# Query/key evacuation reworked: scaling in place in PSUM, the low-half subtraction moved from GPSIMD to VectorE, with the scheduler's steps, durations, block-sum split and iteration order adjusted

A Trainium2 kernel in raw Bass, reviewed for correctness before it was run.

## The reference

~~~python
import numpy as np
import jax
import jax.numpy as jnp
def _softmax(x, axis=-1):
    return jax.nn.softmax(x, axis=axis)
def _gelu(x):
    return jax.nn.gelu(x, approximate=True)
def _silu(x):
    return jax.nn.silu(x)
def _sigmoid(x):
    return jax.nn.sigmoid(x)
def _layernorm(x, axis=-1, eps=1e-05):
    m = jnp.mean(x, axis=axis, keepdims=True)
    v = jnp.var(x, axis=axis, keepdims=True)
    return (x - m) / jnp.sqrt(v + eps)
def _scatter_add(tgt, idx, src, axis=0):
    return tgt.at[idx].add(src)
def _segment_sum(src, seg, n):
    return jax.ops.segment_sum(src, seg, n)
kernel_name = 'mk_sandwich_d1_jaxref_r2_826f98'
def setup_inputs(seed: int=0):
    np.random.seed(seed)
    _w = jnp.asarray
    def _L0_attn_setup():
        import math
        import jax, jax.numpy as jnp
        import numpy as np
        N_HEAD = 16
        STEP_DIM = 4
        def _make_mask(T):
            m = jnp.tril(jnp.ones((T, T), dtype=jnp.float32))
            cols = jnp.arange(T)
            keep_col = cols % STEP_DIM != STEP_DIM - 1
            return m * keep_col[None, :].astype(jnp.float32)
        key = jax.random.key(seed)
        ks = jax.random.split(key, 9)
        B, T, C = (2, 1024, 512)
        s = 1.0 / math.sqrt(C)
        return {'x': jax.random.normal(ks[0], (B, T, C), dtype=jnp.float32), 'Wq': jax.random.normal(ks[1], (C, C), dtype=jnp.float32) * s, 'bq': jnp.zeros((C,), dtype=jnp.float32), 'Wk': jax.random.normal(ks[2], (C, C), dtype=jnp.float32) * s, 'bk': jnp.zeros((C,), dtype=jnp.float32), 'Wv': jax.random.normal(ks[3], (C, C), dtype=jnp.float32) * s, 'bv': jnp.zeros((C,), dtype=jnp.float32), 'Wp': jax.random.normal(ks[4], (C, C), dtype=jnp.float32) * s, 'bp': jnp.zeros((C,), dtype=jnp.float32)}
    _L0_attn_in = _L0_attn_setup()
    def _L0_ffn_setup():
        import jax, jax.numpy as jnp
        import numpy as np
        NUM_OPS, B, T, D = (8, 8, 256, 512)
        key = jax.random.key(seed)
        k1, k2, k3, k4 = jax.random.split(key, 4)
        x = jax.random.normal(k1, (B, T, D), dtype=jnp.float32)
        W = jax.random.normal(k2, (NUM_OPS, D, D), dtype=jnp.float32) * 0.02
        b = jnp.zeros((NUM_OPS, D), dtype=jnp.float32)
        logits = 0.001 * jax.random.normal(k3, (NUM_OPS,), dtype=jnp.float32)
        u = jax.random.uniform(k4, (NUM_OPS,), dtype=jnp.float32, minval=1e-06, maxval=1.0 - 1e-06)
        return {'x': x, 'W': W, 'b': b, 'logits': logits, 'u': u}
    _L0_ffn_in = _L0_ffn_setup()
    _d = {'L0_attn_x': _L0_attn_in['x'], 'L0_attn_Wq': _L0_attn_in['Wq'], 'L0_attn_bq': _L0_attn_in['bq'], 'L0_attn_Wk': _L0_attn_in['Wk'], 'L0_attn_bk': _L0_attn_in['bk'], 'L0_attn_Wv': _L0_attn_in['Wv'], 'L0_attn_bv': _L0_attn_in['bv'], 'L0_attn_Wp': _L0_attn_in['Wp'], 'L0_attn_bp': _L0_attn_in['bp'], 'L0_ffn_W': _L0_ffn_in['W'], 'L0_ffn_b': _L0_ffn_in['b'], 'L0_ffn_logits': _L0_ffn_in['logits'], 'L0_ffn_u': _L0_ffn_in['u']}
    _x0 = _d['L0_attn_x']
    _d['L0_attn_x'] = jax.random.normal(jax.random.fold_in(jax.random.key(seed), 1), (4, 2048, 512), dtype=_x0.dtype)
    del _x0
    return _d
def reference(L0_attn_x, L0_attn_Wq, L0_attn_bq, L0_attn_Wk, L0_attn_bk, L0_attn_Wv, L0_attn_bv, L0_attn_Wp, L0_attn_bp, L0_ffn_W, L0_ffn_b, L0_ffn_logits, L0_ffn_u):
    def _L0_attn_ref(x, Wq, bq, Wk, bk, Wv, bv, Wp, bp):
        import math
        import jax, jax.numpy as jnp
        import numpy as np
        N_HEAD = 16
        STEP_DIM = 4
        def _make_mask(T):
            m = jnp.tril(jnp.ones((T, T), dtype=jnp.float32))
            cols = jnp.arange(T)
            keep_col = cols % STEP_DIM != STEP_DIM - 1
            return m * keep_col[None, :].astype(jnp.float32)
        B, T, C = x.shape
        H = N_HEAD
        D = C // H
        def heads(y):
            return y.reshape(B, T, H, D).transpose(0, 2, 1, 3)
        q = heads(x @ Wq + bq)
        k = heads(x @ Wk + bk)
        v = heads(x @ Wv + bv)
        att = jnp.einsum('bhtd,bhsd->bhts', q, k) * (1.0 / math.sqrt(D))
        mask = _make_mask(T)
        att = jnp.where(mask[None, None, :, :] == 0, -jnp.inf, att)
        att = jax.nn.softmax(att, axis=-1)
        y = jnp.einsum('bhts,bhsd->bhtd', att, v)
        y = y.transpose(0, 2, 1, 3).reshape(B, T, C)
        return y @ Wp + bp
    def _L0_ffn_ref(x, W, b, logits, u):
        import jax, jax.numpy as jnp
        import numpy as np
        NUM_OPS, B, T, D = (8, 8, 256, 512)
        gumbel = -jnp.log(-jnp.log(u))
        idx = jnp.argmax(jax.nn.log_softmax(logits) + gumbel)
        out = jnp.einsum('btd,de->bte', x, W[idx]) + b[idx]
        return out
    x = L0_attn_x
    x = x + _layernorm(_L0_attn_ref(_layernorm(x, axis=-1), L0_attn_Wq, L0_attn_bq, L0_attn_Wk, L0_attn_bk, L0_attn_Wv, L0_attn_bv, L0_attn_Wp, L0_attn_bp), axis=-1)
    x = x + _layernorm(_L0_ffn_ref(_layernorm(x, axis=-1), L0_ffn_W, L0_ffn_b, L0_ffn_logits, L0_ffn_u), axis=-1)
    return x
_drawn_inputs = setup_inputs
def setup_inputs(seed=0):
    import zlib
    import numpy as np
    out = dict(_drawn_inputs(seed))
    spreads = {'L0_attn_bq': (0.0, 0.1),
     'L0_attn_bk': (0.0, 0.1),
     'L0_attn_bv': (0.0, 0.1),
     'L0_attn_bp': (0.0, 0.1),
     'L0_ffn_b': (0.0, 0.1)}
    factors = {}
    for name, (base, spread) in spreads.items():
        noise = np.random.default_rng([zlib.crc32(name.encode()), seed]).standard_normal(out[name].shape)
        drawn = base * np.exp(spread * noise) if base else spread * noise
        out[name] = jnp.asarray(drawn.astype(out[name].dtype))
    for name, factor in factors.items():
        out[name] = (out[name] * factor).astype(out[name].dtype)
    return out
~~~

## The kernel before

This version passed the check below.

Parts that the change does not touch are left out, as marked.

~~~python
import concourse.bass as bass
from concourse import mybir
from contextlib import ExitStack
def chunks(w):
    out, at = [], 0
    while w - at > 512:
        n = min(512, w - at - 96)
        out.append((at, n))
        at += n
    out.append((at, w - at))
    return out
def most_chunks(j):
    return max(len(chunks(384 * j + 96 * (r + 1))) for r in range(4))
def width(j, sb):
    return (512, 512, 344, 176)[max(sb - 3 * j + 1, 0)]
def p_blocks(NB, NJ):
    buf, first, before, held = {}, {}, {}, {}
    ring = [0, 1, 2, 3]
    for u in range(NB * NJ):
        for g in range(4):
            for sb in range(3 * (u % NJ) + 3):
                now = buf[u, g, sb] = ring.pop(0)
# ... lines 23 to 31 left out
class Order:
    LONG = ((15, 20, 26, 27), (40, 40, 31, 35), (51, 51, 41, 42), (63, 57, 46, 58))
    AHEAD, QK, ROW, V, FINISH, EACH = 45, 25, 30, 25, 12, 6
    SWITCH = 100
    LAG = {"pe": 150, "act": 250, "dve": 220, "gp": 200, "sp": 2600, "hbm": 0}
    ENGINES = "pe", "act", "dve", "gp", "sp", "hbm"
    ROUNDS, WINDOWS = 6, (20000, 30000, 45000, 60000)
    BANKS = 8
    TOGETHER, PATIENCE = 2, 0
    EXP = 0.833, 52
    MOST = {"psX": 2, "psW": 2, "psP": 4, "psM": 3, "psS": 4, "psO": 2, "psU": 2, "psH": 2}
    TURNS = {"open": 1, "SC2": 1, "QKH": 2, "XP0": 1, "XP1": 1, "XTF": 2, "MHL": 1, "MROW": 1,
             "XR": 3, "SC": 1}
    MASKED = (False,) * 4
    NARROW = (True,) * 4
    BATCH, QUADS = True, 2
    ONPE = (0, 4, 6, 7)
    def on_pe(self, u, g, sb):
        return sb >= self.ONPE[u % self.NJ]
    def narrow_added(self, u, g):
        return self.NARROW[u % self.NJ]
    def added(self, u, g):
        j = u % self.NJ
# ... lines 55 to 81 left out
    def __init__(self, NB, NJ):
# ... lines 83 to 88 left out
        for u in range(self.NU):
            self.front(u)
            self.attend(u)
            self.finish(u)
        self.users = {key: [] for key in self.steps}
        for key, (_, _, needs, _) in self.steps.items():
            for n in set(needs):
                self.users[n].append(key)
        plans = []
        for window in self.WINDOWS:
            self.rank = {key: step[0] for key, step in self.steps.items()}
            for n in range(self.ROUNDS):
                self.patience = self.PATIENCE * (n > 0)
# ... lines 102 to 109 left out
        self.pe, self.act, self.dve, self.gp, self.sp, self.hbm = (lists[e] for e in self.ENGINES)
    def add(self, engine, rank, ns, name, needs=(), takes=()):
        self.steps[engine, *name] = (rank, ns, needs, takes)
    def us(self, s):
# ... lines 114 to 121 left out
    def startup(self):
# ... lines 123 to 160 left out
        for n in range(2):
            add("dve", 0.5 + 0.2 * n, 5600, ("fold", 2, n), [("dve", "fold", 2, 0) if n else ("dve", "fold", 1), ("dve", "wlow", 3 + n), ("dve", "scales", 1 + n)])
    def moments(self, k, u, r, rank, after):
        if k % 2:
            self.add("dve", rank, 620, ("bias", k, u, r), after + [("dve", "fold", 2, k // 2)])
# ... lines 166 to 180 left out
    def half(self, k, u, r):
        if k == 1:
            return r if u == 0 else 0
        return r % 2 if u == self.NU - 1 else 1
    def turn(self, k, u, r, rank, after, before=()):
        add = self.add
        ring = self.half(k, u, r)
        add("act", rank, 520, ("cast", k, u, r), after, [(f"XP{ring}", ("sp", "turn", k, u, r))] if ring < 2 else [])
        add("gp", rank, 1115, ("low", k, u, r), [("act", "cast", k, u, r)])
        add("sp", rank, 1250, ("turn", k, u, r), [("gp", "low", k, u, r), *before],
            [("XTF", ("pe", "proj", ("f", u, r), 3))] if k == 2 else [])
    def emptying(self, job):
        return ("dve", "join", 1 if job[0] == "p" else 3, *job[1:]) if job[0] in "pf" else ("act", "evac", job)
    def project(self, job, rank, n, ns, needs):
        early = job[0] == "p" and job[1] == self.NU - 1
        for kt in range(4):
            before = [("pe", "proj", job, kt - 1)] if kt else needs
            self.add("pe", rank, 3 * n / 2.4 + 10, ("proj", job, kt),
                     before + [("gp", "olow", job[1], kt)] * early,
                     [] if kt else [("psP" if job[0] in "pf" else "psW", self.emptying(job))] + [("open", ("pe", "proj", job, 3))] * (not early))
        if job[0] in "pf":
            return
        self.add("act", rank, ns, ("evac", job), [("pe", "proj", job, 3)],
                 [("SC2", ("gp", "rest", job))] if job[0] in "qk" else [])
    def front(self, u):
        add, NJ, j = self.add, self.NJ, u % self.NJ
        s = 4 * u
        used = [("pe", "proj", job, 3) for job in self.users(u - 1)] if u else []
        for r in range(4):
            at = self.place(self.peaks_at(s), -self.QK - self.ROW + self.EACH * r) if u else -95 + r
# ... lines 211 to 214 left out
        for mt in range(4):
            for which in "kq":
                job = (which, u, mt)
                at = self.place(self.peaks_at(s + mt), -self.QK + 5 * (which == "q"))
                if u == 0:
                    at = s + mt - 2 + (0.1 if which == "q" else 0)
                n = 384 if which == "k" else 512
                old = u - 1 if which == "q" or j == 0 else u - 1 - j
                used = [("pe", "score", old, mt, 3 * (old % NJ) + 2, a) for a in range(4) if old >= 0]
                self.project(job, at, n, 575 if which == "k" else 890,
                             turned + used + [("dve", "wlow", 0 if which == "q" else 1, mt)])
                add("act", at, 420 if which == "k" else 540, ("high", job), [("act", "evac", job)], [("QKH", ("sp", "spread", job))])
                add("gp", at, 870 if which == "k" else 1110, ("rest", job), [("act", "high", job)])
                add("sp", at, 1950, ("spread", job), [("gp", "rest", job)])
        for a in range(3):
            self.project(("v", u, a), self.place(s, -self.V + 6 * a), 512, 590, turned + [("dve", "wlow", 2)]
                         + [("dve", "fold", 2, min(u - 1, 1))] * (u > 0) + ([("pe", "pv", u // NJ * NJ - 1, 3, 3 * j + 2)] if u >= NJ else []))
    @staticmethod
    def users(u):
        return [(w, u, m) for w in "kq" for m in range(4)] + [("v", u, a) for a in range(3)]
# ... lines 235 to 319 left out
            self.moments(2, u, r, at, [("dve", "join", 1, u, r)])
            self.turn(2, u, r, at, [(self.normer(2, u), "norm", 2, u, r)])
            self.project(("f", u, r), at, 512, 590, [("sp", "turn", 2, u, r), ("dve", "wlow", 4)])
            self.moments(3, u, r, at, [("pe", "proj", ("f", u, r), 3)])
            add("sp", at, 650, ("store", u, r), [("dve", "join", 3, u, r)])
    def run(self):
        left = {key: len(set(step[2])) for key, step in self.steps.items()}
        lists = {e: [] for e in self.ENGINES}
        ready = {e: [] for e in lists}
        for key, n in left.items():
            if not n:
                ready[key[0]].append((self.rank[key], key))
        for x in ready.values():
# ... lines 333 to 392 left out
    def backwards(self, window):
# ... lines 394 to 413 left out
        while True:
            for e in self.ENGINES:
                if not free[e]:
                    continue
                for at, (_, key) in sorted(enumerate(ready[e]),
                                           key=lambda x: e == "pe" and tiled and x[1][1][1] not in ("pv", "sum")):
                    takes = taken.get(key, ())
                    if all(used[t] < most[t] and (t not in self.MOST or banks < self.BANKS) for t in takes):
# ... lines 422 to 426 left out
                        if e == "pe" and tiled != (key[1] in ("pv", "sum")):
                            ns += self.SWITCH
                            tiled = not tiled
                        free[e] = False
                        starts[key] = now + ns
                        events.append((now + ns, "free", key))
                        for n in set(self.steps[key][2]):
                            events.append((now + ns + (self.LAG[n[0]] if n[0] != e else 0), "used", n))
                        for t, until in self.steps[key][3]:
                            events.append((now + ns + self.LAG[until[0]], "empty", t))
                        break
            if not events:
                break
# ... lines 440 to 455 left out
class Lean:
    def __init__(self, e):
        self.e, self.seen = e, {}
    def wait_ge(self, sem, value):
        if self.seen.get(sem.name, 0) < value:
            self.e.wait_ge(sem, value)
            self.seen[sem.name] = value
def sandwich_block(nc, x, Wq, Wk, Wv, bias, Wp, bp, Wf, bf, logits, uni, cf, cb, out):
# ... lines 464 to 468 left out
    ALU = mybir.AluOpType
    ACT = mybir.ActivationFunctionType
    AX = mybir.AxisListType
    RMAX = bass.bass_isa.ReduceOp.max
    NB, T, C = x.shape
    H, D = 16, 32
    NJ = T // 512
    NU = NB * NJ
    MW = 176
    T0 = (0, 168, 336)
    EPS = 1e-5
    XS = 256.0
    SM = float(2.0 ** 15)
    ctx = ExitStack()
    with ctx:
        def sb(name, shape, dt):
            return ctx.enter_context(nc.sbuf_tensor(name, shape, dt))
        WH = sb("WH", [128, 5, 4, 512], F16)
        WL = sb("WL", [128, 5, 4, 512], F16)
        KST = sb("KST", [128, H, 384 * NJ], F16)
        QST = sb("QST", [128, H, 512], F16)
        V = sb("V", [128, 3 * NJ, 512], F32)
        XB = sb("XB", [128, 4, 512], F32)
        XT = sb("XT", [128, 8, 512], F16)
        XTH, XTL = XT[:, 0:4, :], XT[:, 4:8, :]
        XP = sb("XP", [128, 2, 2, 512], F16)
        XF = sb("XF", [128, 2, 8, 128], F16)
        QKH = sb("QKH", [128, 2, 512], F16)
        QKL = sb("QKL", [128, 2, 512], F16)
        SC = sb("SC", [128, 3, 512], F32)
        RS = sb("RS", [128, 16], F32)
        P = sb("P", [128, 4, 4, 512], F32)
        OTH = sb("OTH", [128, 4, 512], F16)
        OTL = sb("OTL", [128, 4, 512], F16)
        YX = sb("YX", [128, 3, 512], F32)
        XR = sb("XR", [128, 3, 512], F32)
        BR = sb("BR", [128, 2, 512], F32)
        CM = sb("CM", [128, 2, 4], F32)
        IDF = YX[:, 1, 256:384]
        ON8 = YX[0:8, 1, 384:512]
        CB = sb("CB", [128, 128 + 512 + 3 * MW], BF16)
        ONES = sb("ONES", [128, 32], F32)
        MP = sb("MP", [128, 2 * 16 * sum(most_chunks(j) for j in range(1, NJ))], F32)
        MHL = sb("MHL", [128, 128], F16)
        MROW = sb("MROW", [128, 128], F16)
        SQ = sb("SQ", [128, 2, 4], F32)
        STA = sb("STA", [128, 2, 4, 6], F32)
        MV = sb("MV", [128, 2, 4, 2], F32)
        RR = sb("RR", [128, 4, 2, 4], F32)
        NHALF = sb("NHALF", [128, 4], F32)
        NM = sb("NM", [128, 2, 2, 4], F32)
        BIA = sb("BIA", [128, 3, 4], F32)
        BIS = sb("BIS", [128, 2, 4], F32)
        WM = sb("WM", [128, 8], F32)
        WMA = sb("WMA", [128, 8], F32)
        TINY = sb("TINY", [128, 16], F32)
        RC, EC, BM, EX, BD, SS = (TINY[:, c] for c in (slice(0, 2), slice(2, 4), slice(4, 6), slice(6, 8), slice(8, 11), slice(11, 14)))
        WX, WARM = TINY[0:8, 14:15], TINY[:, 15:16]
        WD = sb("WD", [8, 8], F32)
        PW = sb("PW", [128, 8], F32)
        SW = sb("SW", [128, 8], F32)
        CO = sb("CO", [128, 8], F32)
        G8 = XR[0:1, 0, 0:80].rearrange("p (k n) -> p k n", n=8)
        GI = XR[0:1, 1, 0:8].bitcast(U32)
        g8 = lambda k: G8[0:1, k, :]
        IDB = CB[:, 0:128]
        MASKM = CB[:, 128:640]
        MASKT = [CB[:, 640 + MW * i:640 + MW * (i + 1)] for i in range(3)]
        stage = [P[:, 0, :, :], P[:, 1, :, :], P[:, 2, :, :], V[:, 3:7, :], V[:, 7:11, :]]
        BVB = YX[:, 2, :].rearrange("p (k n) -> p k n", k=4)
        BP, BF = BR[:, 0, :], BR[:, 1, :]
        acc = ctx.enter_context(nc.psum_tensor("acc", [128, 8, 512], F32))
        order = Order(NB, NJ)
        def sem(name):
            return ctx.enter_context(nc.semaphore(name))
        p_x, p_w, p_m, p_qk, p_pv, p_u = (sem(n) for n in ("p_x", "p_w", "p_m", "p_qk", "p_pv", "p_u"))
        a_p, a_w, a_n, a_c, a_h, a_e, a_o, a_s, a_q, a_v, a_z = (
            sem(n) for n in ("a_p", "a_w", "a_n", "a_c", "a_h", "a_e", "a_o", "a_s", "a_q", "a_v", "a_z"))
        v_p, v_c, v_w, v_f, v_ln, v_n, v_m, v_s, v_o, v_t, v_j, v_z, v_k, v_b = (
            sem(n) for n in ("v_p", "v_c", "v_w", "v_f", "v_ln", "v_n", "v_m", "v_s", "v_o", "v_t", "v_j", "v_z", "v_k", "v_b"))
        g_k, g_ln, g_p, g_q, g_s, g_o = (sem(n) for n in ("g_k", "g_ln", "g_p", "g_q", "g_s", "g_o"))
        d_k, d_cf, d_cb, d_lg, d_lu, d_b, d_bp, d_bf = (
            sem(n) for n in ("d_k", "d_cf", "d_cb", "d_lg", "d_lu", "d_b", "d_bp", "d_bf"))
        d_w = [sem(f"d_w{n}") for n in range(5)]
        d_x = [sem(f"d_x{r}") for r in range(4)]
        d_r = [sem(f"d_r{i}") for i in range(3)]
        d_o = [sem(f"d_o{i}") for i in range(4)]
# ... lines 556 to 560 left out
        PARTS = (((0, 126, 0), (126, 2, 126)), ((0, 1, 128), (1, 126, 129), (127, 1, 255)),
                 ((0, 2, 256), (2, 126, 258)), ((0, 128, None),))
        WMC = ((slice(0, 2), slice(2, 4), slice(0, 4)), (slice(4, 6), slice(6, 7), slice(4, 7)),
               (slice(7, 8), None, slice(7, 8)))
        READY, FOLDED = 6, (7, 12)
        BIAS = 16
        def counted(steps, signals):
            total, value = {}, {}
            for s in steps:
                name, n = signals(s)
                if n:
                    total[name] = total.get(name, 0) + n
                    value[s] = total[name]
            return value
        PE = counted(order.pe, lambda s: {
            "proj": ("w", int(s[0] == "proj" and s[2] == 3)), "fold": ("w", 1), "allmax": ("x", 1), "allspread": ("x", 1), "peak": ("m", 1),
            "score": ("qk", 1), "pv": ("pv", 1), "sum": ("u", 1)}[s[0]])
        AC = counted(order.act, lambda s: ({"q": ("q", 2), "k": ("q", 1), "v": ("v", 1)}[s[1][0]] if s[0] == "evac" else
                                           {"load_b": (None, 0), "choose": ("p", 4), "whigh": ("w", 1), "exp": ("e", 1),
                                            "ohigh": ("o", 1), "square": ("s", 1), "high": ("h", 1), "cast": ("c", 1), "norm": ("n", 2), "centre": ("z", 4)}[s[0]]))
        DV = counted(order.dve, lambda s: {
            "choose": ("p", 4 if s[-1] else 2), "consts": ("c", 6), "wmax": ("p", 1), "bmax": ("p", 3),
            "allmax": ("p", 2), "scales": ("p", (16, 12, 6)[s[-1]] if s[0] == "scales" else 0), "wlow": ("w", 1),
            "fold": ("f", 5 if s[0] == "fold" and len(s) > 2 else 1), "join": ("j", 1), "centre": ("z", 2), "stats": ("ln", 1 if s[0] == "stats" and s[1] % 2 else 4), "bias": ("b", 1), "norm": ("n", 1),
            "peak": ("m", 1), "peaks": ("m", 3), "mask": ("k", 1), "add": ("s", 1), "invert": ("o", 3), "out": ("t", 1)}[s[0]])
        GP = counted(order.gp, lambda s: {
            "kconst": ("k", 1), "rstd": ("ln", 1), "low": ("p", 1), "rest": ("q", 1), "add": ("s", 1),
            "olow": ("o", 1)}[s[0]])
        staged = max(DV[s] for s in (("wlow", 0, 3), ("wlow", 1, 3), ("wlow", 2)))
        q_job = [s[1] for s in order.act if s[0] == "high"]
        q_slot = {s: n for n, s in enumerate(q_job)}
        t_was, held = {}, {}
        for s in order.act:
# ... lines 594 to 599 left out
        p_buf, p_acc, p_prev = p_blocks(NB, NJ)
        def bank(*step):
            return acc[:, order.bank[step], :]
        def emptied(engine, *step):
            if step[0] == "invert":
                return v_o, DV[step] - 2
            if engine == "dve":
                return {"peak": v_m, "peaks": v_m, "fold": v_f, "allmax": v_p, "scales": v_p, "out": v_t, "join": v_j}[step[0]], DV[step]
            if step[0] == "evac":
                return {"q": a_q, "k": a_q, "v": a_v}[step[1][0]], AC[step]
            return a_e, AC[step]
        def maxima(u, g):
            n = most_chunks(u % NJ)
            if u % NJ == 0:
                return maxima(u + NJ - 1, g)[:, :, :, 0:1]
            at = 32 * sum(most_chunks(j) for j in range(1, u % NJ)) + 16 * n * (g % 2)
            return MP[:, at:at + 16 * n].rearrange("p (r a c) -> p r a c", r=4, a=4)
        def halves(k, u, r):
            n = order.half(k, u, r)
            return XP[:, n, :, :] if n < 2 else XF[:, n - 2, :, :].rearrange("p (l k) n -> p l (k n)", l=2)
        def yx(u, r):
            n = 4 * u + r
            return YX[:, n % 3, :] if n < 4 * NU - 1 else XR[:, 0, :]
        def resid(u, r):
            return XR[:, (4 * u + r) % 3, :] if u < NU - 1 else XB[:, r, :]
        def resid_in(u, r):
            n = 4 * u + r
# ... lines 627 to 655 left out
        def _(e):
# ... lines 657 to 660 left out
            for s in order.sp:
# ... lines 662 to 676 left out
                elif kind == "turn":
# ... lines 678 to 683 left out
                    else:
                        n = f_slot[k, u, r]
                        if n > 1:
                            sp.wait_ge(p_w, PE["proj", ("f", *f_job[n - 2][1:]), 3])
                        else:
                            sp.wait_ge(*turned(1, 0, 2 + n))
# ... lines 690 to 706 left out
                elif kind == "kcopy":
                    sp.wait_ge(g_k, 1)
                    for j in range(1, NJ):
                        e.dma_start(KST[96:98, :, 384 * j:384 * j + 384], KST[96:98, :, 0:384]).then_inc(d_k, 16)
                elif kind == "spread":
                    which, u, mt = s[1]
                    j, i = u % NJ, q_slot[s[1]] % 2
                    sp.wait_ge(g_q, GP["rest", s[1]])
                    old = u - 1 if which == "q" or j == 0 else u - 1 - j
                    if old >= 0:
                        sp.wait_ge(p_qk, scored(old, mt))
                    rows_ = ((QKH, 0), (QKL, 32), (QKH, 64)) if which == "k" else ((QKH, 0), (QKH, 32), (QKL, 64))
                    for src, p0 in rows_:
                        if which == "k":
# ... lines 721 to 724 left out
                elif kind == "shift":
                    u, g = s[1:]
                    sp.wait_ge(*turned_m(u, g))
                    sp.wait_ge(v_c, READY)
                    if u:
                        sp.wait_ge(p_qk, scored(u - 1, g))
                    for l in range(2):
                        e.dma_start(QST[96 + l:97 + l, 4 * g:4 * g + 4, :], MROW[16 * l:16 * l + 16, :]).then_inc(d_m[g], 16)
                elif kind == "turn_m":
                    u, g = s[1:]
                    n = 4 * u + g
                    sp.wait_ge(v_m, DV["peaks", u, g])
                    if n:
                        sp.wait_ge(d_m[(n - 1) % 4], 32 * ((n - 1) // 4 + 1))
                    e.dma_start_transpose(MROW[:, :].rearrange("p (o n) -> p o n", o=1), MHL[:, :]).then_inc(d_h, 16)
                elif kind == "load_r":
                    u, r = s[1:]
                    n = 4 * u + r
                    if u == NU - 1:
                        sp.wait_ge(g_p, GP["low", 1, u, r])
                    else:
                        sp.wait_ge(d_o[n % 3], 16 * (n // 3))
                    e.dma_start(resid(u, r), rows(x, u, r)).then_inc(resid_in(u, r)[0], 16)
                elif kind == "store":
                    u, r = s[1:]
                    sp.wait_ge(v_j, DV["join", 3, u, r])
                    e.dma_start(rows(out, u, r), resid(u, r)).then_inc(d_o[(4 * u + r) % 3 if u < NU - 1 else 3], 16)
            for i in range(3):
                sp.wait_ge(d_o[i], 16 * len(range(i, 4 * NU - 4, 3)))
            sp.wait_ge(d_o[3], 64)
            for g in range(4):
                sp.wait_ge(d_m[g], 32 * NU)
        @block.gpsimd
        def _(e):
            gp = Lean(e)
            for s in order.gp:
                kind = s[0]
                if kind == "kconst":
                    e.memset(KST[96:98, :, 0:384], SM).then_inc(g_k, 1)
                    gp.wait_ge(g_k, 1)
                elif kind == "rstd":
                    k, u, r = s[1:]
                    gp.wait_ge(v_c, READY)
                    r0, r1 = order.batch(k, u, r)
                    gp.wait_ge(v_ln, max(DV["stats", k, u, i] for i in range(r0, r1)) - (k + 1) % 2)
                    e.tensor_tensor(RR[:, k, 1, r0:r1], RR[:, k, 0, r0:r1], NHALF[:, 0:r1 - r0], ALU.pow).then_inc(g_ln, 1)
                elif kind == "low":
                    k, u, r = s[1:]
                    gp.wait_ge(*normed(0 if k == 1 else 2, u, r))
                    gp.wait_ge(a_c, AC["cast", k, u, r])
                    src = XB[:, r, :] if k == 1 else resid(u, r)
                    half = halves(k, u, r)
                    e.tensor_tensor(half[:, 1, :], src, half[:, 0, :], ALU.subtract).then_inc(g_p, 1)
                elif kind == "rest":
                    job = s[1]
                    i, n = q_slot[job] % 2, 384 if job[0] == "k" else 512
                    gp.wait_ge(a_h, AC["high", job])
                    e.tensor_tensor(QKL[:, i, 0:n], SC[:, 2, 0:n], QKH[:, i, 0:n], ALU.subtract).then_inc(g_q, 1)
                elif kind == "add":
                    u, g, sb_, a0 = s[1:]
                    j, n = u % NJ, order.added_heads(u, g, sb_, a0)
                    buf, acc, h = p_buf[u, g, sb_], p_acc[u, g], slice(a0, a0 + n)
                    t0 = T0[sb_ - 3 * j] if sb_ >= 3 * j else 0
                    gp.wait_ge(*made(u, g, sb_, a0, n))
                    gp.wait_ge(p_pv, PE["pv", u, g, 0])
                    at = order.added(u, g).index(sb_)
                    if at:
                        for a in range(a0, a0 + n):
                            gp.wait_ge(*summed(u, g, order.added(u, g)[at - 1], a))
                    e.tensor_tensor(P[:, acc, h, t0:512], P[:, acc, h, t0:512], P[:, buf, h, t0:512], ALU.add).then_inc(g_s, 1)
                elif kind == "olow":
                    u, g = s[1:]
                    gp.wait_ge(a_o, AC["ohigh", u, g])
                    e.tensor_tensor(OTL[:, g, :], SC[:, 1, :], OTH[:, g, :], ALU.subtract).then_inc(g_o, 1)
        @block.scalar
        def _(e):
            ac = Lean(e)
            factor = None
            for s in order.act:
                kind = s[0]
                if kind == "load_b":
                    e.dma_start(IDF, cf).then_inc(d_cf, 16)
                    e.dma_start(BIA[:, :, :], bias).then_inc(d_b, 16)
                    e.dma_start(g8(0), logits[None, :]).then_inc(d_lg, 16)
                    e.dma_start(g8(1), uni[None, :]).then_inc(d_lu, 16)
                    ac.wait_ge(v_c, 1)
                    e.activation(WARM[:, :], ONES[:, 0:1], ACT.Identity)
                elif kind == "choose":
# ... lines 813 to 826 left out
                elif kind == "whigh":
                    n = s[1]
                    ac.wait_ge(v_p, DV["scales", (0, 0, 1, 1, 2)[n]] - (11, 11, 7, 7, 1)[n])
                    if n < 2:
                        c = slice(128 * s[2], 128 * s[2] + 128)
                        e.activation(WH[:, n, :, c],
                                     stage[n][:, :, c], ACT.Copy,
                                     scale=SW[:, n:n + 1]).then_inc(a_w, 1)
                    else:
                        e.activation(WH[:, n, :, :].rearrange("p k n -> p (k n)"), stage[n].rearrange("p k n -> p (k n)"),
                                     ACT.Copy, scale=SW[:, n:n + 1]).then_inc(a_w, 1)
                elif kind == "norm":
                    k, u, r = s[1:]
                    i, o = rows_of(k, u, r)
                    ac.wait_ge(v_ln, DV["stats", k, u, r])
                    ac.wait_ge(*scaled(k, u, r))
                    e.activation(NM[:, k // 2, 1, r:r + 1], NM[:, k // 2, 0, r:r + 1], ACT.Copy, scale=RR[:, k, 1, r:r + 1]
                                 ).then_inc(a_n, 1)
                    ac.wait_ge(a_n, AC[s] - 1)
                    e.activation(o, i, ACT.Identity, bias=NM[:, k // 2, 1, r:r + 1], scale=RR[:, k, 1, r:r + 1]).then_inc(a_n, 1)
                elif kind == "cast":
                    k, u, r = s[1:]
                    ac.wait_ge(*normed(0 if k == 1 else 2, u, r))
                    if t_was[k, u, r]:
                        ac.wait_ge(*turned(*t_was[k, u, r]))
                    e.activation(halves(k, u, r)[:, 0, :], XB[:, r, :] if k == 1 else resid(u, r), ACT.Copy).then_inc(a_c, 1)
                elif kind == "evac":
                    job = s[1]
                    name, u, i = job
                    ps = bank("proj", job, 0)
                    ac.wait_ge(p_w, PE["proj", job, 3])
                    if name in "qk":
                        which, n = int(name == "k"), 384 if name == "k" else 512
                        at = q_slot[job]
                        if at:
                            ac.wait_ge(g_q, GP["rest", q_job[at - 1]])
                        if which:
                            e.activation(SC[:, 2, 0:n], ps[:, 0:n], ACT.Identity, bias=BIS[:, 1, i:i + 1],
                                         scale=CO[:, 1:2]).then_inc(a_q, 1)
                        else:
                            v4 = SC[:, 2, :].rearrange("p (g f) -> p g f", f=4)
                            e.activation(v4[:, :, 0:3], ps[:, 0:384].rearrange("p (g f) -> p g f", f=3), ACT.Identity,
                                         bias=BIS[:, 0, i:i + 1], scale=CO[:, 0:1]).then_inc(a_q, 1)
                            e.activation(v4[:, :, 3:4], ps[:, 384:512].rearrange("p (g f) -> p g f", f=1), ACT.Identity,
                                         bias=BIS[:, 0, i:i + 1], scale=CO[:, 0:1]).then_inc(a_q, 1)
                    else:
                        if u:
                            ac.wait_ge(v_f, FOLDED[min(u - 1, 1)])
                        if u >= NJ:
                            ac.wait_ge(p_pv, PE["pv", u // NJ * NJ - 1, 3, 3 * (u % NJ) + 2])
                        e.activation(V[:, 3 * (u % NJ) + i, :], ps, ACT.Copy, scale=CO[:, 2:3]).then_inc(a_v, 1)
                elif kind == "high":
                    job = s[1]
                    at, n = q_slot[job], 384 if job[0] == "k" else 512
                    ac.wait_ge(a_q, AC["evac", job])
                    if at > 1:
                        was, wu, wm = q_job[at - 2]
                        ac.wait_ge(d_qk[was][wm], 48 * (wu + 1))
                    e.activation(QKH[:, at % 2, 0:n], SC[:, 2, 0:n], ACT.Copy).then_inc(a_h, 1)
                elif kind == "square":
                    k, u, r = s[1:]
                    job = ("p" if k == 1 else "f", u, r)
                    ac.wait_ge(v_b, DV["bias", k, u, r])
                    if u:
                        ac.wait_ge(v_ln, DV["stats", k, u - 1, r])
                    if k == 1:
                        n = 4 * u + r
                        if n == 4 * NU - 1:
                            ac.wait_ge(d_o[0], 16 * len(range(0, 4 * NU - 4, 3)))
                        elif n > 2:
                            ac.wait_ge(v_j, DV["join", 3, *divmod(n - 3, 4)])
                    else:
                        ac.wait_ge(g_p, GP["low", 2, u, r])
                    e.activation(yx(u, r) if k == 1 else resid(u, r), bank("proj", job, 0), ACT.Square, scale=512.0 ** -0.5,
                                 accum_out=SQ[:, k // 2, r:r + 1]).then_inc(a_s, 1)
                elif kind == "exp":
# ... lines 903 to 905 left out
                    if factor is None:
                        ac.wait_ge(v_p, DV["scales", 0])
                        factor = e.alloc_register("factor")
                        e.reg_load(factor, EX[0:1, 1:2].bitcast(I32))
                    if order.masked_by_dve(u, sb_):
                        ac.wait_ge(v_k, DV["mask", u, g, sb_, a])
                    else:
                        ac.wait_ge(p_qk, PE[step])
                    was = p_prev.get((u, g, sb_))
                    if was:
# ... lines 916 to 933 left out
        def _(e):
# ... lines 935 to 937 left out
            for s in order.dve:
# ... lines 939 to 946 left out
                elif kind == "choose" and s[1] == 0:
# ... lines 948 to 950 left out
                    dv.wait_ge(v_p, at + 1)
                    e.tensor_scalar(g8(4), g8(0), G8[0:1, 3, 0:1], None, ALU.subtract, ALU.bypass).then_inc(v_p, 1)
                elif kind == "choose":
                    at = DV[s] - 4
                    dv.wait_ge(a_p, 4)
                    e.tensor_scalar(g8(7), g8(4), G8[0:1, 6, 1:2], None, ALU.subtract, ALU.bypass).then_inc(v_p, 1)
                    dv.wait_ge(v_p, at + 1)
                    e.tensor_tensor(g8(7), g8(7), g8(2), ALU.subtract).then_inc(v_p, 1)
                    dv.wait_ge(v_p, at + 2)
                    e.max(g8(8), g8(7)).then_inc(v_p, 1)
                    dv.wait_ge(v_p, at + 3)
                    e.max_index(GI[0:1, :], g8(8), g8(7)).then_inc(v_p, 1)
                elif kind == "stats":
                    k, u, r = s[1:]
                    if k % 2:
                        dv.wait_ge(a_s, AC["square", k, u, r])
                        dv.wait_ge(v_f, FOLDED[k // 2])
                        e.tensor_scalar(RR[:, k, 0, r:r + 1], SQ[:, k // 2, r:r + 1], EC[:, k // 2:k // 2 + 1], None,
                                        ALU.add, ALU.bypass).then_inc(v_ln, 1)
                        continue
                    if k == 0:
                        dv.wait_ge(d_x[r], 16 * len(PARTS[r]) * (u + 1))
                    else:
                        dv.wait_ge(v_j, DV["join", 1, u, r])
                    at = DV[s] - 4
                    e.bn_stats(STA[:, k // 2, r, :], rows_of(k, u, r)[0]).then_inc(v_ln, 1)
                    dv.wait_ge(v_ln, at + 1)
                    e.bn_aggr(MV[:, k // 2, r, :], STA[:, k // 2, r, :]).then_inc(v_ln, 1)
                    dv.wait_ge(v_ln, at + 2)
                    e.tensor_scalar(RR[:, k, 0, r:r + 1], MV[:, k // 2, r, 1:2], EPS, XS ** -2, ALU.add, ALU.mult).then_inc(v_ln, 1)
                    e.tensor_scalar(NM[:, k // 2, 0, r:r + 1], MV[:, k // 2, r, 0:1], -1.0, None, ALU.mult, ALU.bypass).then_inc(v_ln, 1)
                elif kind == "bias":
                    k, u, r = s[1:]
                    job = ("p" if k == 1 else "f", u, r)
                    dv.wait_ge(p_w, PE["proj", job, 3])
                    dv.wait_ge(v_f, FOLDED[k // 2])
                    e.tensor_tensor(bank("proj", job, 0), bank("proj", job, 0), BR[:, k // 2, :], ALU.add).then_inc(v_b, 1)
                elif kind == "norm":
                    k, u, r = s[1:]
                    i, o = rows_of(k, u, r)
                    dv.wait_ge(*scaled(k, u, r))
                    e.tensor_scalar(o, i, MV[:, k // 2, r, 0:1], RR[:, k, 1, r:r + 1], ALU.subtract, ALU.mult).then_inc(v_n, 1)
                elif kind == "join":
                    k, u, r = s[1:]
                    n = 4 * u + r
                    dv.wait_ge(*scaled(k, u, r))
                    dv.wait_ge(a_s, AC["square", k, u, r])
                    if k == 1:
                        dv.wait_ge(*resid_in(u, r))
                        if n == 4 * NU - 1:
                            dv.wait_ge(d_o[0], 16 * len(range(0, 4 * NU - 4, 3)))
                        elif n > 2:
                            dv.wait_ge(v_j, DV["join", 3, *divmod(n - 3, 4)])
                    else:
                        dv.wait_ge(g_p, GP["low", 2, u, r])
                    o, other = (yx(u, r), resid(u, r)) if k == 1 else (resid(u, r), yx(u, r))
                    e.scalar_tensor_tensor(out=o, in0=bank("proj", ("p" if k == 1 else "f", u, r), 0),
                                           scalar=RR[:, k, 1, r:r + 1], in1=other, op0=ALU.mult, op1=ALU.add).then_inc(v_j, 1)
                elif kind == "centre":
                    n = s[1]
# ... lines 1011 to 1311 left out
_INS = ['L0_attn_x', 'L0_attn_Wq', 'L0_attn_Wk', 'L0_attn_Wv', 'bias', 'L0_attn_Wp', 'L0_attn_bp', 'L0_ffn_W',
        'L0_ffn_b', 'L0_ffn_logits', 'L0_ffn_u']
def kernel(**inputs):
# ... lines 1315 to 1321 left out
    def give(name, a):
        arrays[f"in_{name}_dram"] = a
        args.append(nc.dram_tensor(f"in_{name}_dram", a.shape, _mybir.dt.from_np(a.dtype), kind="ExternalInput").ap())
# ... lines 1325 to 1333 left out
    BIG = -1.0e38
# ... lines 1335 to 1345 left out
    args.append(nc.dram_tensor("out_0_dram", shape, _mybir.dt.float32, kind="ExternalOutput").ap())
# ... lines 1347 to 1350 left out
~~~

## The change

The Q and K projections are scaled and biased in place in their PSUM bank. The fp16 high half is cast straight from that bank, and the fp16 remainder is taken by VectorE from the same bank. This drops one SBUF staging row and its one-deep turn, and takes a two-input operation off the slow GPSIMD engine. The freed GPSIMD time goes to more block additions through `ONPE = (0, 4, 7, 8)`. Ordered dictionaries replace sets so that the generated schedule is the same on every build.

~~~diff
--- before.py
+++ after.py
@@ -39,14 +39,14 @@
     BANKS = 8
     TOGETHER, PATIENCE = 2, 0
     EXP = 0.833, 52
     MOST = {"psX": 2, "psW": 2, "psP": 4, "psM": 3, "psS": 4, "psO": 2, "psU": 2, "psH": 2}
-    TURNS = {"open": 1, "SC2": 1, "QKH": 2, "XP0": 1, "XP1": 1, "XTF": 2, "MHL": 1, "MROW": 1,
+    TURNS = {"open": 1, "QKH": 2, "XP0": 1, "XP1": 1, "XTF": 2, "MHL": 1, "MROW": 1,
              "XR": 3, "SC": 1}
     MASKED = (False,) * 4
     NARROW = (True,) * 4
     BATCH, QUADS = True, 2
-    ONPE = (0, 4, 6, 7)
+    ONPE = (0, 4, 7, 8)
     def on_pe(self, u, g, sb):
         return sb >= self.ONPE[u % self.NJ]
     def narrow_added(self, u, g):
         return self.NARROW[u % self.NJ]
@@ -91,9 +91,9 @@
             self.attend(u)
             self.finish(u)
         self.users = {key: [] for key in self.steps}
         for key, (_, _, needs, _) in self.steps.items():
-            for n in set(needs):
+            for n in dict.fromkeys(needs):
                 self.users[n].append(key)
         plans = []
         for window in self.WINDOWS:
             self.rank = {key: step[0] for key, step in self.steps.items()}
@@ -189,9 +189,11 @@
         add("gp", rank, 1115, ("low", k, u, r), [("act", "cast", k, u, r)])
         add("sp", rank, 1250, ("turn", k, u, r), [("gp", "low", k, u, r), *before],
             [("XTF", ("pe", "proj", ("f", u, r), 3))] if k == 2 else [])
     def emptying(self, job):
-        return ("dve", "join", 1 if job[0] == "p" else 3, *job[1:]) if job[0] in "pf" else ("act", "evac", job)
+        if job[0] == "v":
+            return "act", "evac", job
+        return ("dve", "join", 1 if job[0] == "p" else 3, *job[1:]) if job[0] in "pf" else ("dve", "rest", job)
     def project(self, job, rank, n, ns, needs):
         early = job[0] == "p" and job[1] == self.NU - 1
         for kt in range(4):
             before = [("pe", "proj", job, kt - 1)] if kt else needs
@@ -199,10 +201,9 @@
                      before + [("gp", "olow", job[1], kt)] * early,
                      [] if kt else [("psP" if job[0] in "pf" else "psW", self.emptying(job))] + [("open", ("pe", "proj", job, 3))] * (not early))
         if job[0] in "pf":
             return
-        self.add("act", rank, ns, ("evac", job), [("pe", "proj", job, 3)],
-                 [("SC2", ("gp", "rest", job))] if job[0] in "qk" else [])
+        self.add("act", rank, ns, ("evac", job), [("pe", "proj", job, 3)])
     def front(self, u):
         add, NJ, j = self.add, self.NJ, u % self.NJ
         s = 4 * u
         used = [("pe", "proj", job, 3) for job in self.users(u - 1)] if u else []
@@ -220,13 +221,13 @@
                     at = s + mt - 2 + (0.1 if which == "q" else 0)
                 n = 384 if which == "k" else 512
                 old = u - 1 if which == "q" or j == 0 else u - 1 - j
                 used = [("pe", "score", old, mt, 3 * (old % NJ) + 2, a) for a in range(4) if old >= 0]
-                self.project(job, at, n, 575 if which == "k" else 890,
+                self.project(job, at, n, 555 if which == "k" else 662,
                              turned + used + [("dve", "wlow", 0 if which == "q" else 1, mt)])
-                add("act", at, 420 if which == "k" else 540, ("high", job), [("act", "evac", job)], [("QKH", ("sp", "spread", job))])
-                add("gp", at, 870 if which == "k" else 1110, ("rest", job), [("act", "high", job)])
-                add("sp", at, 1950, ("spread", job), [("gp", "rest", job)])
+                add("act", at, 420 if which == "k" else 620, ("high", job), [("act", "evac", job)], [("QKH", ("sp", "spread", job))])
+                add("dve", at, 475 if which == "k" else 680, ("rest", job), [("act", "high", job)])
+                add("sp", at, 1950, ("spread", job), [("dve", "rest", job)])
         for a in range(3):
             self.project(("v", u, a), self.place(s, -self.V + 6 * a), 512, 590, turned + [("dve", "wlow", 2)]
                          + [("dve", "fold", 2, min(u - 1, 1))] * (u > 0) + ([("pe", "pv", u // NJ * NJ - 1, 3, 3 * j + 2)] if u >= NJ else []))
     @staticmethod
@@ -322,9 +323,9 @@
             self.project(("f", u, r), at, 512, 590, [("sp", "turn", 2, u, r), ("dve", "wlow", 4)])
             self.moments(3, u, r, at, [("pe", "proj", ("f", u, r), 3)])
             add("sp", at, 650, ("store", u, r), [("dve", "join", 3, u, r)])
     def run(self):
-        left = {key: len(set(step[2])) for key, step in self.steps.items()}
+        left = {key: len(dict.fromkeys(step[2])) for key, step in self.steps.items()}
         lists = {e: [] for e in self.ENGINES}
         ready = {e: [] for e in lists}
         for key, n in left.items():
             if not n:
@@ -429,9 +430,9 @@
                             tiled = not tiled
                         free[e] = False
                         starts[key] = now + ns
                         events.append((now + ns, "free", key))
-                        for n in set(self.steps[key][2]):
+                        for n in dict.fromkeys(self.steps[key][2]):
                             events.append((now + ns + (self.LAG[n[0]] if n[0] != e else 0), "used", n))
                         for t, until in self.steps[key][3]:
                             events.append((now + ns + self.LAG[until[0]], "empty", t))
                         break
@@ -494,9 +495,9 @@
         XP = sb("XP", [128, 2, 2, 512], F16)
         XF = sb("XF", [128, 2, 8, 128], F16)
         QKH = sb("QKH", [128, 2, 512], F16)
         QKL = sb("QKL", [128, 2, 512], F16)
-        SC = sb("SC", [128, 3, 512], F32)
+        SC = sb("SC", [128, 2, 512], F32)
         RS = sb("RS", [128, 16], F32)
         P = sb("P", [128, 4, 4, 512], F32)
         OTH = sb("OTH", [128, 4, 512], F16)
         OTL = sb("OTL", [128, 4, 512], F16)
@@ -543,11 +544,11 @@
             return ctx.enter_context(nc.semaphore(name))
         p_x, p_w, p_m, p_qk, p_pv, p_u = (sem(n) for n in ("p_x", "p_w", "p_m", "p_qk", "p_pv", "p_u"))
         a_p, a_w, a_n, a_c, a_h, a_e, a_o, a_s, a_q, a_v, a_z = (
             sem(n) for n in ("a_p", "a_w", "a_n", "a_c", "a_h", "a_e", "a_o", "a_s", "a_q", "a_v", "a_z"))
-        v_p, v_c, v_w, v_f, v_ln, v_n, v_m, v_s, v_o, v_t, v_j, v_z, v_k, v_b = (
-            sem(n) for n in ("v_p", "v_c", "v_w", "v_f", "v_ln", "v_n", "v_m", "v_s", "v_o", "v_t", "v_j", "v_z", "v_k", "v_b"))
-        g_k, g_ln, g_p, g_q, g_s, g_o = (sem(n) for n in ("g_k", "g_ln", "g_p", "g_q", "g_s", "g_o"))
+        v_p, v_c, v_w, v_f, v_ln, v_n, v_m, v_s, v_o, v_t, v_j, v_z, v_k, v_b, v_q = (
+            sem(n) for n in ("v_p", "v_c", "v_w", "v_f", "v_ln", "v_n", "v_m", "v_s", "v_o", "v_t", "v_j", "v_z", "v_k", "v_b", "v_q"))
+        g_k, g_ln, g_p, g_s, g_o = (sem(n) for n in ("g_k", "g_ln", "g_p", "g_s", "g_o"))
         d_k, d_cf, d_cb, d_lg, d_lu, d_b, d_bp, d_bf = (
             sem(n) for n in ("d_k", "d_cf", "d_cb", "d_lg", "d_lu", "d_b", "d_bp", "d_bf"))
         d_w = [sem(f"d_w{n}") for n in range(5)]
         d_x = [sem(f"d_x{r}") for r in range(4)]
@@ -574,18 +575,18 @@
             return value
         PE = counted(order.pe, lambda s: {
             "proj": ("w", int(s[0] == "proj" and s[2] == 3)), "fold": ("w", 1), "allmax": ("x", 1), "allspread": ("x", 1), "peak": ("m", 1),
             "score": ("qk", 1), "pv": ("pv", 1), "sum": ("u", 1)}[s[0]])
-        AC = counted(order.act, lambda s: ({"q": ("q", 2), "k": ("q", 1), "v": ("v", 1)}[s[1][0]] if s[0] == "evac" else
+        AC = counted(order.act, lambda s: ({"q": ("q", 1), "k": ("q", 1), "v": ("v", 1)}[s[1][0]] if s[0] == "evac" else
                                            {"load_b": (None, 0), "choose": ("p", 4), "whigh": ("w", 1), "exp": ("e", 1),
-                                            "ohigh": ("o", 1), "square": ("s", 1), "high": ("h", 1), "cast": ("c", 1), "norm": ("n", 2), "centre": ("z", 4)}[s[0]]))
+                                            "ohigh": ("o", 1), "square": ("s", 1), "high": ("h", 2 if s[0] == "high" and s[1][0] == "q" else 1), "cast": ("c", 1), "norm": ("n", 2), "centre": ("z", 4)}[s[0]]))
         DV = counted(order.dve, lambda s: {
             "choose": ("p", 4 if s[-1] else 2), "consts": ("c", 6), "wmax": ("p", 1), "bmax": ("p", 3),
             "allmax": ("p", 2), "scales": ("p", (16, 12, 6)[s[-1]] if s[0] == "scales" else 0), "wlow": ("w", 1),
-            "fold": ("f", 5 if s[0] == "fold" and len(s) > 2 else 1), "join": ("j", 1), "centre": ("z", 2), "stats": ("ln", 1 if s[0] == "stats" and s[1] % 2 else 4), "bias": ("b", 1), "norm": ("n", 1),
+            "fold": ("f", 5 if s[0] == "fold" and len(s) > 2 else 1), "join": ("j", 1), "centre": ("z", 2), "stats": ("ln", 1 if s[0] == "stats" and s[1] % 2 else 4), "bias": ("b", 1), "rest": ("q", 2 if s[0] == "rest" and s[1][0] == "q" else 1), "norm": ("n", 1),
             "peak": ("m", 1), "peaks": ("m", 3), "mask": ("k", 1), "add": ("s", 1), "invert": ("o", 3), "out": ("t", 1)}[s[0]])
         GP = counted(order.gp, lambda s: {
-            "kconst": ("k", 1), "rstd": ("ln", 1), "low": ("p", 1), "rest": ("q", 1), "add": ("s", 1),
+            "kconst": ("k", 1), "rstd": ("ln", 1), "low": ("p", 1), "add": ("s", 1),
             "olow": ("o", 1)}[s[0]])
         staged = max(DV[s] for s in (("wlow", 0, 3), ("wlow", 1, 3), ("wlow", 2)))
         q_job = [s[1] for s in order.act if s[0] == "high"]
         q_slot = {s: n for n, s in enumerate(q_job)}
@@ -603,9 +604,9 @@
         def emptied(engine, *step):
             if step[0] == "invert":
                 return v_o, DV[step] - 2
             if engine == "dve":
-                return {"peak": v_m, "peaks": v_m, "fold": v_f, "allmax": v_p, "scales": v_p, "out": v_t, "join": v_j}[step[0]], DV[step]
+                return {"peak": v_m, "peaks": v_m, "fold": v_f, "allmax": v_p, "scales": v_p, "out": v_t, "join": v_j, "rest": v_q}[step[0]], DV[step]
             if step[0] == "evac":
                 return {"q": a_q, "k": a_q, "v": a_v}[step[1][0]], AC[step]
             return a_e, AC[step]
         def maxima(u, g):
@@ -616,8 +617,14 @@
             return MP[:, at:at + 16 * n].rearrange("p (r a c) -> p r a c", r=4, a=4)
         def halves(k, u, r):
             n = order.half(k, u, r)
             return XP[:, n, :, :] if n < 2 else XF[:, n - 2, :, :].rearrange("p (l k) n -> p l (k n)", l=2)
+        def parts(t, job):
+            i = q_slot[job] % 2
+            if job[0] == "k":
+                return [(t[:, i, 0:384].rearrange("p (g f) -> p g f", f=3), slice(0, 384))]
+            v4 = t[:, i, :].rearrange("p (g f) -> p g f", f=4)
+            return [(v4[:, :, 0:3], slice(0, 384)), (v4[:, :, 3:4], slice(384, 512))]
         def yx(u, r):
             n = 4 * u + r
             return YX[:, n % 3, :] if n < 4 * NU - 1 else XR[:, 0, :]
         def resid(u, r):
@@ -710,9 +717,9 @@
                         e.dma_start(KST[96:98, :, 384 * j:384 * j + 384], KST[96:98, :, 0:384]).then_inc(d_k, 16)
                 elif kind == "spread":
                     which, u, mt = s[1]
                     j, i = u % NJ, q_slot[s[1]] % 2
-                    sp.wait_ge(g_q, GP["rest", s[1]])
+                    sp.wait_ge(v_q, DV["rest", s[1]])
                     old = u - 1 if which == "q" or j == 0 else u - 1 - j
                     if old >= 0:
                         sp.wait_ge(p_qk, scored(old, mt))
                     rows_ = ((QKH, 0), (QKL, 32), (QKH, 64)) if which == "k" else ((QKH, 0), (QKH, 32), (QKL, 64))
@@ -774,13 +781,8 @@
                     gp.wait_ge(a_c, AC["cast", k, u, r])
                     src = XB[:, r, :] if k == 1 else resid(u, r)
                     half = halves(k, u, r)
                     e.tensor_tensor(half[:, 1, :], src, half[:, 0, :], ALU.subtract).then_inc(g_p, 1)
-                elif kind == "rest":
-                    job = s[1]
-                    i, n = q_slot[job] % 2, 384 if job[0] == "k" else 512
-                    gp.wait_ge(a_h, AC["high", job])
-                    e.tensor_tensor(QKL[:, i, 0:n], SC[:, 2, 0:n], QKH[:, i, 0:n], ALU.subtract).then_inc(g_q, 1)
                 elif kind == "add":
                     u, g, sb_, a0 = s[1:]
                     j, n = u % NJ, order.added_heads(u, g, sb_, a0)
                     buf, acc, h = p_buf[u, g, sb_], p_acc[u, g], slice(a0, a0 + n)
@@ -856,34 +858,26 @@
                     ps = bank("proj", job, 0)
                     ac.wait_ge(p_w, PE["proj", job, 3])
                     if name in "qk":
                         which, n = int(name == "k"), 384 if name == "k" else 512
-                        at = q_slot[job]
-                        if at:
-                            ac.wait_ge(g_q, GP["rest", q_job[at - 1]])
-                        if which:
-                            e.activation(SC[:, 2, 0:n], ps[:, 0:n], ACT.Identity, bias=BIS[:, 1, i:i + 1],
-                                         scale=CO[:, 1:2]).then_inc(a_q, 1)
-                        else:
-                            v4 = SC[:, 2, :].rearrange("p (g f) -> p g f", f=4)
-                            e.activation(v4[:, :, 0:3], ps[:, 0:384].rearrange("p (g f) -> p g f", f=3), ACT.Identity,
-                                         bias=BIS[:, 0, i:i + 1], scale=CO[:, 0:1]).then_inc(a_q, 1)
-                            e.activation(v4[:, :, 3:4], ps[:, 384:512].rearrange("p (g f) -> p g f", f=1), ACT.Identity,
-                                         bias=BIS[:, 0, i:i + 1], scale=CO[:, 0:1]).then_inc(a_q, 1)
+                        e.activation(ps[:, 0:n], ps[:, 0:n], ACT.Identity, bias=BIS[:, which, i:i + 1],
+                                     scale=CO[:, which:which + 1]).then_inc(a_q, 1)
                     else:
                         if u:
                             ac.wait_ge(v_f, FOLDED[min(u - 1, 1)])
                         if u >= NJ:
                             ac.wait_ge(p_pv, PE["pv", u // NJ * NJ - 1, 3, 3 * (u % NJ) + 2])
                         e.activation(V[:, 3 * (u % NJ) + i, :], ps, ACT.Copy, scale=CO[:, 2:3]).then_inc(a_v, 1)
                 elif kind == "high":
                     job = s[1]
-                    at, n = q_slot[job], 384 if job[0] == "k" else 512
+                    at = q_slot[job]
                     ac.wait_ge(a_q, AC["evac", job])
                     if at > 1:
                         was, wu, wm = q_job[at - 2]
                         ac.wait_ge(d_qk[was][wm], 48 * (wu + 1))
-                    e.activation(QKH[:, at % 2, 0:n], SC[:, 2, 0:n], ACT.Copy).then_inc(a_h, 1)
+                    for o, c in parts(QKH, job):
+                        e.activation(o, bank("proj", job, 0)[:, c].rearrange("p (g f) -> p g f", f=o.shape[2]), ACT.Copy
+                                     ).then_inc(a_h, 1)
                 elif kind == "square":
                     k, u, r = s[1:]
                     job = ("p" if k == 1 else "f", u, r)
                     ac.wait_ge(v_b, DV["bias", k, u, r])
@@ -978,8 +972,14 @@
                     e.bn_aggr(MV[:, k // 2, r, :], STA[:, k // 2, r, :]).then_inc(v_ln, 1)
                     dv.wait_ge(v_ln, at + 2)
                     e.tensor_scalar(RR[:, k, 0, r:r + 1], MV[:, k // 2, r, 1:2], EPS, XS ** -2, ALU.add, ALU.mult).then_inc(v_ln, 1)
                     e.tensor_scalar(NM[:, k // 2, 0, r:r + 1], MV[:, k // 2, r, 0:1], -1.0, None, ALU.mult, ALU.bypass).then_inc(v_ln, 1)
+                elif kind == "rest":
+                    job = s[1]
+                    dv.wait_ge(a_h, AC["high", job])
+                    for (o, c), (high, _) in zip(parts(QKL, job), parts(QKH, job)):
+                        e.tensor_tensor(o, bank("proj", job, 0)[:, c].rearrange("p (g f) -> p g f", f=o.shape[2]), high,
+                                        ALU.subtract).then_inc(v_q, 1)
                 elif kind == "bias":
                     k, u, r = s[1:]
                     job = ("p" if k == 1 else "f", u, r)
                     dv.wait_ge(p_w, PE["proj", job, 3])
~~~

## The check

The check is the build for the chip, then a run in the instruction-level simulator with its race detector on. The run must end, and the outputs must be finite and agree with the reference within bounds. The ways it can end:

A. it passes
B. a data race: two accesses to the same memory (SBUF, PSUM or DRAM) that nothing orders, a PSUM bank conflict among them
C. a semaphore race: a wait that different increments can meet, or an increment or clear that is not ordered with a wait and can change what the wait sees
D. deadlock or hang: instructions wait on each other for ever, whether the build finds the cycle, the simulator stops, or the run times out
E. NaN or inf turns up in an output or on the way
F. wrong values: finite, but they differ from the reference by more than the check allows
G. a read of memory that was never written or still holds another tile's data, or an access out of bounds
H. the build refuses the kernel: no space, an operand or instruction that the hardware rules do not allow, or a check of the builder such as low-precision accumulation
I. the chip stops the program with an error

## The review, before the run

**PSUM bank of a q/k job.** PE writes it, ACT rewrites it (`evac`), ACT reads it (`high`), and DVE reads it (`rest`).
- `evac` waits `p_w` for `PE["proj", job, 3]`, and `high` waits `a_q` for `AC["evac", job]`.
- `rest` waits `a_h` for `AC["high", job]`, so ACT and DVE never share the bank at one time.
- The bank is released by `("dve", "rest", job)` in `emptying`. `emptied` maps that to `v_q, DV[step]`, which is the value after the last instruction of the job. The next `proj` is therefore behind all three users.
- `v` jobs still release on `a_v`.

**Counts.**
- `evac` of q is now one instruction, and its table entry drops from 2 to 1.
- `high` and `rest` issue two instructions for q and one for k, because `parts` returns two pieces or one. The tables say `2 if ... s[1][0] == "q" else 1` for both `h` and `q`.
- `a_h` has only ACT as incrementer and `v_q` only DVE, so no wait can be met by a foreign increment.
- `g_q` is gone from the declaration, from GP and from the `spread` wait. `v_q` takes its place, so the number of semaphores is unchanged.

**QKH and QKL slots.**
- `high` of slot number `at` waits `d_qk[was][wm]` for 48·(wu+1), which is all three DMAs of job at−2.
- Those DMAs were issued after `v_q` of that job, so its `rest` has finished reading QKH. The new `rest` inherits the ordering for QKL through `a_h`.
- `spread` waits `v_q`, which covers the ACT write of QKH transitively.

**Layout.**
- For q, columns 0:384 go to `v4[:, :, 0:3]` and 384:512 to `v4[:, :, 3:4]`, as the old `evac` did through SC.
- Both sides are [128,128,3] and [128,128,1].
- For k, `(g f)` with f=3 over 384 contiguous columns keeps the old order. The DMAs see the same layout.

**Operand rules.**
- `evac` writes fp32 into PSUM. The Trainium skill's PSUM page requires a 4-byte dtype for such writes and allows VectorE one PSUM tensor input. `rest` has one PSUM input and one SBUF input.
- ACT writes leave the written-bits alone by the same page. In-place arithmetic on a finished projection bank already exists in the `bias` step.

**SC.** The third row is dropped. In the code shown, only `evac`, `high` and the GP `rest` used row 2, and all three are rewritten. `olow` uses row 1. A use in the omitted parts would be out of bounds, but nothing points to one.

**Numerics.** The value is still rounded once to fp32, then split into an fp16 high half and an fp16 remainder. The bias and scale columns match: `which` is 0 for q and 1 for k.

**ONPE.**
- For j=2, block 6 moves to the adders. It is the first diagonal block, with `T0[0] = 0` and width 512.
- For j=1 the same kind of block, sb=3, was already added, since `ONPE[1] = 4`. For j=3, block 7 lies below the diagonal at 9.
- The visible GP `add` gets its start, buffer and predecessor generically from `added`, `p_buf` and `T0`. Only the fp32 summation order changes.

**Scheduler.** Each new real wait has a modelled need or take: `rest` on `high`, `spread` on `rest`, and `psW` until `rest`. No `SC2` take remains in the code shown. `dict.fromkeys` removes duplicates as `set` did, so `left` and `users` stay consistent.

**Least trusted place.** The model gives QKH two places, and the line of `run` that decides when one is free is left out, while the code uses `at % 2` in ACT order.
- With the one-deep `SC2` gone, DVE could run the remainders of jobs A and B as B, A. If the model counted the places as interchangeable, it could then start C's `high` after B's spread, while the machine waits for A's.
- A hang would follow if A's `rest` sat in DVE order behind work that depends on ACT after C's `high`.
- The model charges a spread 1950 ns plus 2600 ns of lag, so A must stay overtaken for about 4.5 µs. The initial ranks rise with `mt`, with k just before q of the same `mt`, so two successive overtakings are improbable. No visible line forbids them.

Chances: A 0.80, B 0.04, C 0.02, D 0.06, E 0.01, F 0.03, G 0.02, H 0.02, I 0.00.

Forecast: A

## The result

The version passed the check. It also gave the right result on a Trainium2 chip.

## Why

The riskiest move makes the projection's PSUM bank a working buffer for three instruction groups after the matmuls. For one q or k job the bank is written by PE, rewritten in place by ACT, read by ACT and read by DVE. Each hand-over has a wait:

- `evac` follows the last matmul through `ac.wait_ge(p_w, PE["proj", job, 3])`.
- `high` follows `evac` through `ac.wait_ge(a_q, AC["evac", job])`. ACT needs this wait although both instructions are its own, because program order on one engine does not by itself make a write visible to the next instruction; the kernel waits the same way in `ac.wait_ge(a_n, AC[s] - 1)`.
- `rest` follows `high` through `dv.wait_ge(a_h, AC["high", job])`. ACT has therefore left the bank before DVE enters it.

The release moved with the last reader. `emptying` now gives `("dve", "rest", job)` for q and k, and `emptied` gained `"rest": v_q`. Left at `("act", "evac", job)`, the bank could have gone to another matmul group while `high` and `rest` still had to read it. That would be a race or wrong Q and K values. The PE lines that wait on `emptied` are left out, so their use rests on the pass.

The counts moved in three places together. `evac` of q fell from two instructions to one, and its table entry with it. `high` and `rest` of q rose to two because `parts` returns two pieces, and their entries read `2 if ... s[1][0] == "q" else 1`. An entry left at 1 for `high` would make later `a_h` targets lag the real increments by one per q job. `rest` could then pass its wait before the cast it depends on. An entry left at 2 for `evac` would set the `a_q` targets ahead of the real increments. At the latest the `high` of the job evacuated last would wait for a value that `a_q` never reaches, and the run would hang.

The QKH and QKL slots keep their two-deep turn. `high` of job number `at` waits for `48 * (wu + 1)` on the semaphore of job `at - 2`. The spread behind that semaphore waits `v_q` for its own `rest`, so both the DMAs and the DVE read of QKH are over. `rest` writes QKL only after `a_h` of the same job, and so inherits that order.

The layout still matches. The old `evac` put columns 0:384 into `v4[:, :, 0:3]` and 384:512 into `v4[:, :, 3:4]` of SC. `parts` makes the same split in QKH and QKL, and `rest` zips the two lists so that each piece subtracts its own high half. Writing the pieces to `v4[:, :, 1:4]` and `v4[:, :, 0:1]` instead would have permuted the query columns.

The operand rules hold. `evac` writes fp32 into PSUM, and `rest` takes one operand from PSUM and one from SBUF. The Trainium skill's page "PSUM — Partial Sum Buffer" asks for 4-byte writes and allows VectorE one PSUM tensor input.

The `ONPE` change moves block 6 of `j = 2` and block 7 of `j = 3` to the added blocks. The sum is the same up to fp32 order, and the output stayed within bounds.

The evidence does not settle whether other shapes or plans would avoid a slot-order deadlock. The plan's `QKH` take has two places and the code picks `at % 2` in ACT order; the line of `run` that judges the take is left out. The plan that was built ends. No plan in which `rest` jobs overtake one another was shown, and none was isolated in a run (not run). No version with a single part of the change was run either.

## On a chip

Two of ACT, DVE and PE in one PSUM bank and quadrant at once raise an error on the chip and spoil data, as the Trainium skill's PSUM page says; the check counts such a conflict among the data races. The waits shown order PE before ACT and ACT before DVE for this bank, the PE wait on the release is in lines left out, and the one chip run reported gave the right result. It says nothing of other shapes or of speed.

## The review in hindsight

The forecast was right. The deciding step was the PSUM bank chain: "`high` waits `a_q` for `AC["evac", job]`", `rest` on `a_h`, and the release moved to "`("dve", "rest", job)` in `emptying`". With the instruction counts of q and k matched to their table entries, that answered the race and miscount suspicions in the changed lines, apart from the PE wait on the release, which is left out.

The doubt over `at % 2` against the two `QKH` places was fair, since the line of `run` that judges the take is left out. It was rated as improbable by arithmetic on the modelled times rather than closed by a line. The pass shows that the plan built here does not hang; it does not show that every plan is free of that cycle.

One small gap remains. The review says `dict.fromkeys` removes duplicates as `set` did, but in its scheduler paragraph it does not draw the further point that the order of events is now fixed. That matters because the plan is what decides whether the doubtful overtaking occurs.

## What to carry to other kernels

When an evacuation is replaced by work in place in PSUM, move the bank's release to the last reader, and check that the model's release and the semaphore it maps to name the same instruction. When a step changes how many instructions it issues, recount its table entry on each engine and for each job type. Give VectorE at most one tensor input from PSUM, and keep VectorE and ScalarE writes there to 4-byte dtypes. Where a scheduler counts slots as interchangeable but the code picks them by index, look for an order in which the two disagree.
